# A change to a kernel

A Trainium2 kernel in raw Bass. Each change is traced through the code before it is run; then its result is given, and at the end why.

## The inputs

The reference program's inputs, by name, type and shape:

~~~text
x: float32 [2, 1024, 256]
ctx_1024: float32 [2, 77, 256]
L0_xattn_ln1_w: float32 [256]
L0_xattn_ln1_b: float32 [256]
L0_xattn_ln2_w: float32 [256]
L0_xattn_ln2_b: float32 [256]
L0_xattn_Wq: float32 [256, 1024]
L0_xattn_Wkv: float32 [256, 2048]
L0_xattn_Wo: float32 [1024, 256]
L0_ffn_Wr: float32 [8, 256]
L0_ffn_br: float32 [8]
L0_ffn_W1: float32 [8, 1024, 256]
L0_ffn_b1: float32 [8, 1024]
L0_ffn_W2: float32 [8, 256, 1024]
L0_ffn_b2: float32 [8, 256]
L0_ffn_gamma: float32 [256]
L0_ffn_beta: float32 [256]
L1_xattn_Wq: float32 [256, 256]
L1_xattn_bq: float32 [256]
L1_xattn_Wk: float32 [256, 256]
L1_xattn_bk: float32 [256]
L1_xattn_Wv: float32 [256, 256]
L1_xattn_bv: float32 [256]
L1_xattn_Wo: float32 [256, 256]
L1_xattn_bo: float32 [256]
L1_ffn_Wr: float32 [256, 8]
L1_ffn_router_bias: float32 [8]
L1_ffn_Wg: float32 [4, 256, 128]
L1_ffn_Wu: float32 [4, 256, 128]
L1_ffn_Wd: float32 [4, 128, 256]
L1_ffn_conv_w: float32 [4, 1, 256]
L1_ffn_conv_b: float32 [256]
~~~

## The kernel

This version passes the check below. Parts that the changes do not touch are left out, as marked.

~~~python
from contextlib import ExitStack
import concourse.bass as bass
from concourse import mybir
P = 128
ALU = mybir.AluOpType
ACT = mybir.ActivationFunctionType
AX = mybir.AxisListType
F32 = mybir.dt.float32
F32R = mybir.dt.float32r
U32 = mybir.dt.uint32
BF16 = mybir.dt.bfloat16
F16 = mybir.dt.float16
RMAX = bass.bass_isa.ReduceOp.max
B, T, D = 2, 1024, 256
S = 77
SP = S + 1
NC = D // P
NT = B * T // P
# ... lines 19 to 22 left out
NK = T + SP
NKP = NK + 2
HALF = 512
# ... lines 26 to 33 left out
E0, F0 = 8, 1024
FC = F0 // P
GR = B * T // HALF
# ... lines 37 to 39 left out
H1, D1 = 16, 16
# ... lines 41 to 44 left out
RANDL = (("h", "h"), ("h", "l"), ("l", "h"))
def program(nc, x, ctx, ln1w, ln1b, ln2w, ln2b, wqk0, wv0, wo0, wr, rbias, w1, b1, w2, b2, gb,
            watt, bqk1, bvo1, wgu, wd, convw, convb, out):
    stack = ExitStack()
    with stack:
        def sb(name, shape, dt=F32):
            return stack.enter_context(nc.sbuf_tensor(name, shape, dt))
        def sem(name):
            return stack.enter_context(nc.semaphore(name))
        ps = stack.enter_context(nc.psum_tensor("ps", [P, 8, HALF], F32))
# ... lines 55 to 63 left out
        ident = sb("ident", [P, P])
# ... lines 65 to 69 left out
        def sb0(name, shape, dt=F32):
            return st0.enter_context(nc.sbuf_tensor(name, shape, dt))
# ... lines 72 to 79 left out
        Q = {k: sb0("Q_" + k, [P, T], F32R) for k in "hl"}
        K = {k: sb0("K_" + k, [P, NKP], F32R) for k in "hl"}
# ... lines 82 to 101 left out
        XT = {k: sb("XT_" + k, [P, NC, B, PAD + T], F32R) for k in "hl"}
        wr_raw = sb("wr_raw", [P, 2, NC, E0])
        wrs = {k: sb("wr_" + k, [P, 2, NC, E0], F32R) for k in "hl"}
        rb = sb("rb", [P, 2, E0])
        iota8 = sb("iota8", [P, E0])
        logits = sb("logits", [P, NT, E0])
        top = sb("top", [P, NT, 8])
        topi = sb("topi", [P, NT, 8], U32)
        topf = sb("topf", [P, NT, 2])
        rw = sb("rw", [P, 4, NT])
# ... lines 112 to 125 stand in the diff
        hf = sb1("hf", [P, 2, HALF])
        hs = {k: sb1("h_" + k, [P, 4, HALF], F32R) for k in "hl"}
        st1.close()
# ... lines 129 to 151 stand in the diff
        Q1 = {k: sb2("Q1_" + k, [P, NC, B, T], F32R) for k in "hl"}
        m1 = sb2("m1", [P, B, TB, H1])
        NM = sb2("NM", [H1, B, T], F32R)
        PT1 = sb2("PT1", [P, RING1, HALF])
        PR1 = sb2("PR1", [P, RING1, HALF], F16)
        rs8 = sb2("rs8", [P, TB])
        A1T = {k: sb2("A1T_" + k, [P, NC, HALF], F32R) for k in "hl"}
        st2.close()
        st3 = ExitStack()
        def sb3(name, shape, dt=F32):
            return st3.enter_context(nc.sbuf_tensor(name, shape, dt))
        LT1 = sb3("LT1", [E1, GR, HALF])
        wgu_raw = sb3("wgu_raw", [P, EM, 2, NC, P])
        wgus = {k: sb3("wgu_" + k, [P, EM, 2, NC, P], F32R) for k in "hl"}
        wd_raw = sb3("wd_raw", [P, EM, D])
        wds = {k: sb3("wd_" + k, [P, EM, D], F32R) for k in "hl"}
        cw = sb3("cw", [P, 2, TAPS * NC])
        cwh = sb3("cwh", [P, TAPS * NC], F32R)
        diag = {k: sb3("diag_" + k, [P, TAPS * NC, P], F32R) for k in "hl"}
# ... lines 171 to 174 left out
        gs = {k: sb3("g_" + k, [P, 3, HALF], F32R) for k in "hl"}
        reluY = sb3("reluY", [P, 4, D])
# ... lines 177 to 179 left out
        s_zero = sem("context_cleared")
# ... lines 181 to 225 left out
        s_RT = sem("routing_weights_transposed")
        s_w1_raw, s_w2_raw = sem("w1_loaded"), sem("w2_loaded")
        s_w1, s_w2 = sem("w1_split"), sem("w2_split")
# ... lines 229 to 231 left out
        s_hhi = sem("hidden_hi_ready")
        s_hf = sem("hidden_bank_free")
        s_hlo = sem("hidden_lo_ready")
        s_down = sem("hidden_used")
# ... lines 236 to 241 stand in the diff
        s_a1e = sem("layer1_bank_free")
        s_kd = sem("layer1_key_blocks_hi")
        s_kdl = sem("layer1_key_blocks_lo")
        s_vb, s_vbr = sem("layer1_value_bounds"), sem("layer1_value_bound_ready")
# ... lines 246 to 268 left out
        s_ones = sem("layer1_constants_ready")
        def flat4(t):
            return t[:].rearrange("p a b c -> p (a b c)")
        def flat(t):
            return t[:] if len(t.shape) == 2 else t[:].rearrange(
                "p a b -> p (a b)" if len(t.shape) == 3 else "p a b c -> p (a b c)")
        chain = [0]
        def link(dve, ins):
            chain[0] += 1
            ins.then_inc(s_dve, 1)
            dve.wait_ge(s_dve, chain[0])
        lns = [0]
        def ln_sums(dve, src, t0, n):
            for t in range(t0, t0 + n):
                ins = nc.vector.bn_stats(stats[:, t, :], src[:, t, :])
# ... lines 284 to 294 left out
            nc.vector.tensor_scalar(var, sq, 1.0 / D, EPS, ALU.mult, ALU.add).then_inc(s_var, 1)
        def ln_apply(dve, src, dst, t0, n, last=None):
            lns[0] += 1
            dve.wait_ge(s_rstd, lns[0])
            for t in range(t0, t0 + n):
                ins = nc.vector.tensor_scalar(dst[:, t, :], src[:, t, :], ln_tmp[:, 0, t:t + 1], ln_tmp[:, 4, t:t + 1],
# ... lines 301 to 303 left out
            else:
                ins.then_inc(last, 1)
        def normalise(dve, src, dst, t0, n, last=None):
# ... lines 307 to 343 left out
        tbank = [ps[:, 6, :], ps[:, 7, :]]
# ... lines 345 to 347 left out
        score1 = [ps[0:S, 3, :], ps[0:S, 4, :]]
        pv1 = [ps[:, i, 0:TB * (D1 + 1)].rearrange("p (t d) -> p t d", t=TB) for i in (5, 2)]
        CT_JOB, K_JOB, V_JOB, Q_JOB, NM_JOB, OUT_JOB = 0, 2, 4, 6, 14, 18
        def max1_banks(i):
            a = 3 * (i % 2) if i < TB * NC else 0
            return ps[:, a:a + 2, 0:HC // 2 * SP]
        WA_ORDER = (1, 2, 0, 3)
# ... lines 355 to 362 left out
        A_AT, WO_AT = 1, 3
        M1_AT, M1_MAX, M1_T = 1, 9, 12
        QK_AT, M0_AT, M0_MAX, M0_T = 13, 19, 27, 29
        WQK_AT, WO_SPLIT_AT = 9, 16
# ... lines 367 to 374 stand in the diff
                for k in range(2):
                    emit(2 * i + k, k, i, True)
            for k in range(2):
                emit(E0 - 2 + k, k, E0 // 2 - 1, k == 0)
        block = stack.enter_context(nc.Block())
        @block.sync
        def _(sp):
            sp.wait_ge(s_zero, 1)
            sp.dma_start(C[0:S], ctx.rearrange("b s d -> s b d")).then_inc(s_in, 16)
            sp.dma_start(C[S:SP], ctx[:, S - 1:S, :].rearrange("b s d -> s b d")).then_inc(s_in, 16)
            for i, w in enumerate((ln1w, ln1b, ln2w, ln2b)):
# ... lines 386 to 392 left out
            def stack_head(h):
                r = slice(HD * h, HD * h + HD)
                for dst, src in ((QA[h][0:HD], Q["h"][r]), (QA[h][HD:P], Q["h"][r]), (QB[h][0:HD], Q["l"][r])):
                    sp.dma_start(dst.bitcast(F32), src.bitcast(F32)).then_inc(s_stack[h], 16)
                for dst, src in ((KA[h][0:HD, 0:NK], K["h"][r, 0:NK]), (KA[h][HD:P, 0:NK], K["l"][r, 0:NK]),
                                 (KB[h][0:HD, 0:NK], K["h"][r, 0:NK])):
                    sp.dma_start(dst.bitcast(F32), src.bitcast(F32)).then_inc(s_stack[h], 16)
# ... lines 400 to 430 left out
            for dst, src in ((wr_raw, wr), (rb, rbias.partition_broadcast(P)), (b2s, b2),
                             (gbs, gb.partition_broadcast(P))):
                sp.dma_start(dst[:], src).then_inc(s_in1, 16)
            for k in range(2):
                sp.dma_start(b1e[:, k], b1[k]).then_inc(s_b1e[k], 16)
            sp.dma_start(w1_raw[:], w1[0]).then_inc(s_w1_raw, 16)
            sp.dma_start(w2_raw[:], w2[0]).then_inc(s_w2_raw, 16)
            def load_expert(e):
                sp.wait_ge(s_w1, 2 * FC * e)
                sp.dma_start(w1_raw[:], w1[e] if isinstance(e, int) else w1[bass.ds(e, 1)].squeeze(0)) \
                    .then_inc(s_w1_raw, 16)
# ... lines 442 to 447 stand in the diff
                    e = 2 * i + 2 + k
# ... lines 449 to 461 stand in the diff
            for g in range(GR):
                sp.wait_ge(s_acc1, 4 * EM * (g + 1))
                sp.dma_start(out[g // 2, HALF * (g % 2):HALF * (g % 2) + HALF].rearrange("(t p) d -> p t d", p=P),
                             X[:, 4 * g:4 * g + 4, :]).then_inc(s_out, 16)
            sp.wait_ge(s_out, 16 * GR)
        @block.gpsimd
        def _(pool):
            nc.gpsimd.memset(C[:], 0.0).then_inc(s_zero, 1)
            nc.gpsimd.memset(nhalf[:], -0.5).then_inc(s_const, 1)
            nc.gpsimd.memset(ident[:], 0.0).then_inc(s_const, 1)
# ... lines 472 to 475 left out
            nc.gpsimd.affine_select(out=ident[:], in_=ident[:], compare_op=ALU.not_equal, fill=1.0, base=0,
# ... lines 477 to 480 left out
            def split(raw, parts, loaded, n, done):
                pool.wait_ge(loaded, 16 * n + 16)
                nc.gpsimd.tensor_tensor(flat(parts["h"]), flat(raw), zeros[:, 0:1].to_broadcast([P, flat(raw).shape[1]]),
                                        ALU.add).then_inc(done, 1)
# ... lines 485 to 488 left out
            def latents_lo(k, b, c, h):
# ... lines 490 to 493 left out
                nc.gpsimd.tensor_tensor(lat["l"][:, b, c, cols], latf[:, 0:n],
                                        lat["h"][:, b, c, cols].bitcast(F32), ALU.subtract).then_inc(s_lat_lo, 1)
# ... lines 496 to 503 left out
            nc.gpsimd.tensor_tensor(wv["l"][:, 0], wv_raw[:, 0], wv["h"][:, 0].bitcast(F32), ALU.subtract).then_inc(s_wv, 1)
            split(wo_raw, wo, s_wo_raw, 0, s_wo)
            def turn(b, i, g, nb):
                for s in range(STEPS):
                    if not on_vector(s):
                        m = P if s % KT < TB else S
                        pool.wait_ge(s_exp, STEPS * g + s + 1 + 2)
                        nc.gpsimd.tensor_tensor(PR[0:m, s % RING, :], PT[0:m, s % RING, :], upper(s)[0:m],
                                                ALU.subtract).then_inc(s_rem_pool, 1)
                    if nb is not None and s == WQK_AT:
# ... lines 514 to 520 left out
                    split(wo_raw, wo, s_wo_raw, (PAIRS + 1) * b, s_wo)
            turns(pool, turn, batch=next_batch)
            def split_part(raw, hi, lo, done, n):
                nc.gpsimd.tensor_tensor(hi, raw, zeros[:, 0:1].to_broadcast([P, raw.shape[1]]), ALU.add).then_inc(done, 1)
# ... lines 525 to 530 stand in the diff
                nc.gpsimd.memset(XT[k][:, :, :, 0:PAD].bitcast(F32), 0.0).then_inc(s_const, 1)
            for g in range(GR):
                rstds(pool, 4 * g)
            for f in range(FC):
                for i, (parts, raw, done) in enumerate(((w1s, w1_raw, s_w1), (w2s, w2_raw, s_w2))):
                    pool.wait_ge(s_w0h, 2 * f + i + 1)
                    nc.gpsimd.tensor_tensor(parts["l"][:, 0, f], raw[:, f], parts["h"][:, 0, f].bitcast(F32),
                                            ALU.subtract).then_inc(done, 2)
            def expert(e, k, i, more):
                for u in range(UNITS):
                    n = UNITS * e + u
                    pool.wait_ge(s_hf, n + 1 + 2)
                    nc.gpsimd.tensor_tensor(hs["l"][:, u % 4], hf[:, u % 2], hs["h"][:, u % 4].bitcast(F32),
                                            ALU.subtract).then_inc(s_hlo, 1)
                    if more and u in SPLIT_AFTER:
# ... lines 546 to 551 stand in the diff
                if j == 0:
                    pool.wait_ge(s_down, UNITS * e + 4)
                if f == 0:
                    pool.wait_ge(loaded, 16 * e + 32)
# ... lines 556 to 562 stand in the diff
            nc.gpsimd.memset(hmask[:], 1.0).then_inc(s_const, 1)
            nc.gpsimd.memset(vb[:], 0.0).then_inc(s_const, 1)
            pool.wait_ge(s_const, CONST1 + 5)
            nc.gpsimd.affine_select(out=mask_f[:, 0, :], in_=mask_f[:, 0, :], compare_op=ALU.is_ge, fill=-1e30, base=0,
# ... lines 567 to 569 left out
            nc.gpsimd.affine_select(out=hmask[:], in_=hmask[:], compare_op=ALU.is_ge, fill=0.0, base=0,
                                    pattern=[[-D1, HC]], channel_multiplier=1).then_inc(s_const, 1)
            pool.wait_ge(s_const, CONST1 + 8)
            nc.gpsimd.affine_select(out=hmask[:], in_=hmask[:], compare_op=ALU.is_ge, fill=0.0, base=D1 - 1,
# ... lines 574 to 583 stand in the diff
                    keys = K1["l"][:, c, b * SP:b * SP + SP].bitcast(F32)
                    nc.gpsimd.tensor_tensor(KD["l"][:, b, c], keys.unsqueeze(1).to_broadcast([P, HC, SP]),
                                            hmask[:].unsqueeze(2).to_broadcast([P, HC, SP]), ALU.mult).then_inc(s_kdl, 1)
            pool.wait_ge(s_vb, 1)
            nc.gpsimd.partition_all_reduce(vb[:, 1:2], vb[:, 0:1], P, RMAX).then_inc(s_vbr, 1)
            for k in range(0, K1S, 2):
                pool.wait_ge(s_ex1, k + 1)
                nc.gpsimd.tensor_tensor(PR1[0:S, k % RING1, :], PT1[0:S, k % RING1, :], upper1(k)[0:S],
                                        ALU.subtract).then_inc(s_r1p, 1)
# ... lines 593 to 601 left out
            split_part(flat(wd_raw), flat(wds["h"]), flat(wds["l"]), s_w3, 1)
            for n in range(GR * EM):
                pool.wait_ge(s_ghi, n + 1)
                nc.gpsimd.tensor_tensor(gs["l"][:, n % 3], gated[:, n % 2], gs["h"][:, n % 3].bitcast(F32),
                                        ALU.subtract).then_inc(s_glo, 1)
        @block.scalar
        def _(act):
            act.wait_ge(s_in, 16 * 6)
            for k, (b, c, h) in enumerate(LATJOBS):
# ... lines 611 to 613 left out
                nc.scalar.activation(lat["h"][:, b, c, HALF * h:HALF * h + n], shared[k % 2][:, 0:n], ACT.Identity,
                                     bias=lnp[:, w + 1, c:c + 1], scale=lnp[:, w, c:c + 1]).then_inc(s_lat_hi, 1)
            act.wait_ge(s_wv_raw, 16)
            for c in range(NC):
                nc.scalar.copy(wv["h"][:, c], wv_raw[:, c]).then_inc(s_wvh, 1)
            def round_qk(j, job, bk):
                act.wait_ge(s_job, job + 1)
                dst = (Q["h"][:, 0:HALF], Q["h"][:, HALF:T], K["h"][:, 0:HALF], K["h"][:, HALF:T], K["h"][:, T:NK])[j]
                nc.scalar.copy(dst, bk[:, 0:SP] if j == 4 else bk).then_inc(s_cast, 1)
# ... lines 623 to 637 left out
            def att_hi(job, j):
                act.wait_ge(s_job, job + j + 1)
                nc.scalar.copy(ATT["h"][:, HALF * j:HALF * j + HALF], bank(j)).then_inc(s_cast, 1)
            def turn(b, i, g, nb):
                for s in range(STEPS):
# ... lines 643 to 648 left out
                    if at >= 0 and at % KT == KT - 1:
# ... lines 650 to 652 left out
                        nc.scalar.copy(PVS[:, u % 2], pv_bank).then_inc(s_pvc, 1)
# ... lines 654 to 663 left out
            def flush(b, job, cast):
                for j in range(2):
                    act.wait_ge(s_job, job + j + 1)
                    nc.scalar.copy(ATT["h"][:, HALF * j:HALF * j + HALF], shared[(job + j) % 2]).then_inc(s_cast, 1)
            turns(act, turn, next_batch, flush)
            def group_hi(z, g):
                for k in (2 * g, 2 * g + 1):
                    c, b, h = TJOBS[k]
                    act.wait_ge(s_tj, XJ * z + k + 1)
                    nc.scalar.copy(XT["h"][:, c, b, PAD + HALF * h:PAD + HALF * h + HALF], t_banks(z)[k % 2]) \
                        .then_inc(s_thi, 1)
            def copy_logits(layer, LT):
                for g in range(GR):
                    act.wait_ge(s_rt, GR * layer + g + 1)
                    nc.scalar.copy(LT[:, g, :], tbank[g % 2][0:E0]).then_inc(s_lt, 1)
            for g in range(GR):
                group_hi(0, g)
                for f in (2 * g, 2 * g + 1):
                    for parts, raw, loaded in ((w1s, w1_raw, s_w1_raw), (w2s, w2_raw, s_w2_raw)):
                        act.wait_ge(loaded, 16)
                        nc.scalar.copy(parts["h"][:, 0, f], raw[:, f]).then_inc(s_w0h, 1)
            copy_logits(0, LT0)
# ... lines 686 to 691 stand in the diff
                    n = UNITS * e + u
                    act.wait_ge(s_up, n + 1)
# ... lines 694 to 718 stand in the diff
            def round_out(g):
                for c in range(NC):
                    j = OUT_JOB + 4 * g + c
                    round_job(j, A1T["h"][:, c, :], tbank[j % 2])
            for k in range(K1S):
# ... lines 724 to 726 left out
                nc.scalar.activation(PT1[0:S, k % RING1, :], score1[k % 2], ACT.Exp, scale=D1 ** -0.5).then_inc(s_ex1, 1)
# ... lines 728 to 740 left out
            for n in range(GR * EM):
# ... lines 742 to 748 left out
                nc.scalar.copy(gs["h"][:, n % 3], gated[:, n % 2]).then_inc(s_ghi, 1)
                g, e = divmod(n, EM)
                if e < NC:
# ... lines 752 to 755 left out
                    nc.scalar.activation(convT[:, i % 2], ps[:, 7, :], ACT.Identity, bias=cb[:, e:e + 1]).then_inc(s_convc, 1)
        @block.vector
        def _(dve):
# ... lines 759 to 774 left out
            for k, (b, c, h) in enumerate(LATJOBS):
# ... lines 776 to 783 left out
                nc.vector.tensor_scalar(latf[:, 0:n], shared[k % 2][:, 0:n], lnp[:, w, c:c + 1],
                                        lnp[:, w + 1, c:c + 1], ALU.mult, ALU.add).then_inc(s_lat_f, 1)
# ... lines 786 to 791 left out
            nc.vector.tensor_tensor(wv["l"][:, 1], wv_raw[:, 1], wv["h"][:, 1].bitcast(F32), ALU.subtract).then_inc(s_wv, 1)
# ... lines 793 to 800 left out
            def rest_qk(j, cast, bk):
# ... lines 802 to 804 left out
                part = Q if which == "q" else K
                n = cols.stop - cols.start
                nc.vector.tensor_tensor(part["l"][:, cols], bk[:, 0:n], part["h"][:, cols].bitcast(F32),
                                        ALU.subtract).then_inc(s_jobfree, 1)
# ... lines 809 to 865 left out
            def turn(b, i, g, nb):
                for s in range(STEPS):
                    if s % KT == 1 and s > 1:
                        unit_done(g, s // KT - 1)
                    if on_vector(s + AHEAD - 1) and s + AHEAD - 1 < STEPS:
# ... lines 871 to 873 left out
                        nc.vector.tensor_tensor(PR[0:m, r % RING, :], PT[0:m, r % RING, :], upper(r)[0:m],
                                                ALU.subtract).then_inc(s_rem_dve, 1)
# ... lines 876 to 912 left out
            def group_lo(z, g):
                for k in (2 * g, 2 * g + 1):
# ... lines 915 to 917 left out
                    nc.vector.tensor_tensor(XT["l"][:, c, b, cols], t_banks(z)[k % 2], XT["h"][:, c, b, cols].bitcast(F32),
                                            ALU.subtract).then_inc(s_tfree, 1)
# ... lines 920 to 923 left out
            def top_two(src):
                for t in range(NT):
                    ins = nc.vector.max(top[:, t, :], src[:, t, :])
                link(dve, ins)
                for t in range(NT):
                    ins = nc.vector.max_index(topi[:, t, :], top[:, t, :], src[:, t, :])
                link(dve, ins)
                link(dve, nc.vector.tensor_copy(topf[:], topi[:, :, 0:2]))
                for k in range(2):
                    ins = nc.vector.tensor_tensor(oh[:, k], over_tokens(iota8[:]), over_experts(topf[:, :, k]), ALU.is_equal)
# ... lines 934 to 943 left out
            nc.vector.tensor_tensor(wrs["l"][:], wr_raw[:], wrs["h"][:].bitcast(F32), ALU.subtract).then_inc(s_wr, 1)
# ... lines 945 to 949 left out
            nc.vector.tensor_tensor(rw[:, 0, :], top[:, :, 1], top[:, :, 0], ALU.subtract).then_inc(s_rexp_in, 1)
# ... lines 951 to 954 left out
            for k in range(2):
                ins = nc.vector.tensor_tensor(oh[:, k], oh[:, k], over_experts(rw[:, 2 + k, :]), ALU.mult)
            link(dve, ins)
            nc.vector.tensor_tensor(R[:], oh[:, 0], oh[:, 1], ALU.add).then_inc(s_R, 1)
            def hidden(e, k, u):
# ... lines 960 to 962 left out
                nc.vector.tensor_scalar(hf[:, u % 2], hidden_banks[u % 2], b1e[:, k, u % FC:u % FC + 1], 0.0,
                                        ALU.add, ALU.max).then_inc(s_hf, 1)
            def routed_b2(j):
                dve.wait_ge(s_bt, j + 1)
                if j < 4:
                    nc.vector.tensor_copy(RT[:, 4 * j:4 * j + 4, :],
                                          tbank[j % 2][0:E0].rearrange("p (t q) -> p t q", t=4)).then_inc(s_RT, 1)
                else:
                    yt = Y[:, 2 * (j - 4):2 * (j - 4) + 2, :]
                    nc.vector.tensor_tensor(yt, yt, tbank[j % 2].rearrange("p (t d) -> p t d", t=2), ALU.add) \
                        .then_inc(s_RT, 1)
            def finish_group(g, part):
                ys, xs = Y[:, 4 * g:4 * g + 4, :], X[:, 4 * g:4 * g + 4, :]
# ... lines 976 to 992 stand in the diff
                    if u + UP_AHEAD < UNITS:
                        hidden(e, k, u + UP_AHEAD)
                    elif more:
# ... lines 996 to 1001 stand in the diff
                        finish_group(u // FC - 1, u % FC)
                    if u % FC == FC - 1:
                        if routing:
                            dve.wait_ge(s_RT, 8 if u < B2_UNITS else B2_UNITS)
                        add_group(e, u // FC)
            def add_group(e, g):
                dve.wait_ge(s_down, UNITS * e + FC * (g + 1) + 4)
                for t in range(4):
                    yt = Y[:, 4 * g + t, :]
                    ins = nc.vector.scalar_tensor_tensor(out=yt, in0=acc_banks[g % 2][:, t * D:t * D + D],
                                                         scalar=R[:, 4 * g + t, bass.ds(e, 1)], in1=yt,
                                                         op0=ALU.mult, op1=ALU.add)
                ins.then_inc(s_accfree, 1)
# ... lines 1015 to 1050 stand in the diff
            for b in range(B):
                for c in range(NC):
                    keys = K1["h"][:, c, b * SP:b * SP + SP].bitcast(F32)
                    nc.vector.tensor_tensor(KD["h"][:, b, c], keys.unsqueeze(1).to_broadcast([P, HC, SP]),
                                            hmask[:].unsqueeze(2).to_broadcast([P, HC, SP]), ALU.mult).then_inc(s_kd, 1)
            for i, (b, c, h) in enumerate(QJOBS):
                cols = slice(HALF * h, HALF * h + HALF)
                rest_job(4 + i, Q1["l"][:, c, b, cols], tbank[(Q_JOB + i) % 2], Q1["h"][:, c, b, cols],
                         bqk[:, 0, c:c + 1])
            def max1(i):
                b, t, c = i // (TB * NC), i // NC % TB, i % NC
                dve.wait_ge(s_mx1, i + 1)
                nc.vector.reduce_max(m1[:, b, t, HC * c:HC * c + HC].rearrange("p (a h) -> p a h", a=2),
                                     max1_banks(i).rearrange("p a (h s) -> p a h s", s=SP), AX.X).then_inc(s_m8, 1)
            def max1_rows(b, half):
                j = NM_JOB + 2 * b + half
                dve.wait_ge(s_a1, j + 1)
                nc.vector.tensor_scalar(NM[:, b, HALF * half:HALF * half + HALF], tbank[j % 2][0:H1], -1.0, None,
                                        ALU.mult).then_inc(s_a1e, 1)
            def norm1(n):
                b, h = divmod(n, H1)
                dve.wait_ge(s_pv1, 2 * n + 2)
                nc.vector.reciprocal(rs8[:], pv1[n % 2][:, :, D1]).then_inc(s_rs1, 1)
# ... lines 1074 to 1081 left out
            def add_out1(g, i):
                j = OUT_JOB + 4 * g + 2 + i
                dve.wait_ge(s_a1, j + 1)
                xt = X[:, 4 * g + 2 * i:4 * g + 2 * i + 2, :]
                nc.vector.tensor_tensor(xt, xt, tbank[j % 2].rearrange("p (t d) -> p t d", t=2), ALU.add) \
                    .then_inc(s_a1e, 1)
# ... lines 1088 to 1098 left out
            for b in range(B):
                ins = nc.vector.tensor_scalar(V1["h"][0:S, b, :, 0:D1], V1f[0:S, b], vs1[0:S, 0:1], None, ALU.mult)
# ... lines 1101 to 1105 left out
            for k in range(K1S):
# ... lines 1107 to 1109 left out
                if r % 2 == 1 and r < K1S:
                    dve.wait_ge(s_ex1, r + 1)
                    nc.vector.tensor_tensor(PR1[0:S, r % RING1, :], PT1[0:S, r % RING1, :], upper1(r)[0:S],
                                            ALU.subtract).then_inc(s_r1v, 1)
# ... lines 1114 to 1122 left out
                if k in OUT_LN:
                    g = OUT_LN[k]
                    dve.wait_ge(s_a1e, OUT_JOB + 4 * g + 4)
# ... lines 1126 to 1131 left out
            for g in range(GR // 2, GR):
# ... lines 1133 to 1135 left out
                dve.wait_ge(s_a1e, OUT_JOB + 4 * g + 4)
# ... lines 1137 to 1142 left out
            for k in range(TAPS * NC):
                for i, u in enumerate("hl"):
                    src = cwh[:, k:k + 1].bitcast(F32) if u == "h" else cw[:, 1, k:k + 1]
                    ins = nc.vector.tensor_scalar(diag[u][:, k, :], ident[:], src, None, ALU.mult)
            ins.then_inc(s_w3d, 1)
# ... lines 1148 to 1159 left out
            def own_terms(g):
                ys, xs = Y[:, 4 * g:4 * g + 4, :], X[:, 4 * g:4 * g + 4, :]
                link(dve, nc.vector.tensor_scalar(reluY[:], ys, 0.0, None, ALU.max))
                for t in range(4):
                    ins = nc.vector.scalar_tensor_tensor(out=xs[:, t, :], in0=ys[:, t, :], scalar=rw[:, 1, 4 * g + t:4 * g + t + 1],
                                                         in1=xs[:, t, :], op0=ALU.mult, op1=ALU.add)
                link(dve, ins)
                for t in range(4):
                    ins = nc.vector.scalar_tensor_tensor(out=xs[:, t, :], in0=reluY[:, t, :],
# ... lines 1169 to 1183 left out
            def add1(n):
                g, e = divmod(n, EM)
                for t in range(4):
# ... lines 1187 to 1189 left out
                    ins = nc.vector.scalar_tensor_tensor(out=xt, in0=down_banks[t // 2][:, t % 2 * D:t % 2 * D + D],
# ... lines 1191 to 1203 left out
        def _(pe):
# ... lines 1205 to 1218 left out
            def product(o, pairs, **kw):
                n = len(pairs)
                for k, (l, r) in enumerate(pairs):
                    mm = nc.tensor.matmul(o, l, r, start=(k == 0), stop=(k == n - 1), **kw)
                return mm
# ... lines 1224 to 1361 left out
            def transposes(z, g):
                pe.wait_ge(s_xn, GR * z + g + 1)
                for k in (2 * g, 2 * g + 1):
                    c, b, h = TJOBS[k]
                    if k >= 2:
                        pe.wait_ge(s_tfree, XJ * z + k - 1)
# ... lines 1368 to 1374 stand in the diff
                    mm.then_inc(s_tj, 1)
            def group(u, c, g):
                return XT[u][:, c, g // 2, PAD + HALF * (g % 2):PAD + HALF * (g % 2) + HALF]
            def route(z, layer, LT):
                pe.wait_ge(s_tfree, XJ * z + XJ)
                pe.wait_ge(s_wr, 2)
                for g in range(GR):
                    if g >= 2:
                        pe.wait_ge(s_lt, GR * layer + g - 1)
                    product(tbank[g % 2][0:E0], [(wrs[v][:, layer, c, :], group(u, c, g))
                                                 for c in range(NC) for u, v in RANDL]).then_inc(s_rt, 1)
                pe.wait_ge(s_lt, GR * layer + GR)
                for t in range(NT):
                    mm = nc.tensor.transpose(tbank[0][:, t * E0:t * E0 + E0], LT[:, t // 4, t % 4 * P:t % 4 * P + P],
                                             ident[0:E0, 0:E0])
# ... lines 1390 to 1392 left out
            route(0, 0, LT0)
            def routed_b2(j):
                if j == 0:
                    pe.wait_ge(s_R, 1)
                else:
                    pe.wait_ge(s_RT, 4 if j == 4 else max(1, j - 1))
# ... lines 1399 to 1406 left out
            def up(e, k, u):
                g, f = divmod(u, FC)
                pe.wait_ge(s_hf, UNITS * e + u + 1)
                if g == 0:
                    pe.wait_ge(s_w1, 2 * FC * e + 2 * f + 2)
                product(hidden_banks[u % 2], [(w1s[a][:, k, f, c * P:c * P + P], group(b, c, g))
                                              for c in range(NC) for a, b in RANDL]).then_inc(s_up, 1)
            def down(e, k, u):
                g, f = divmod(u, FC)
                if f == 0:
                    pe.wait_ge(s_accfree, GR * e + g + 1)
                if g == 0:
                    pe.wait_ge(s_w2, 2 * FC * e + 2 * f + 2)
                pe.wait_ge(s_hlo, UNITS * e + u + 1 + 2)
                for t in range(4):
                    o = acc_banks[g % 2][:, t * D:t * D + D]
                    for j, (a, b) in enumerate(RANDL):
                        mm = nc.tensor.matmul(o, hs[a][:, u % 4, t * P:t * P + P], w2s[b][:, k, f, :],
# ... lines 1425 to 1430 stand in the diff
                        up(e, k, u + UP_AHEAD)
                    elif more:
# ... lines 1433 to 1438 stand in the diff
            for u in range(UP_AHEAD):
                up(0, 0, u)
            experts(pe, expert)
            for g in range(GR - 2, GR):
# ... lines 1443 to 1469 stand in the diff
                                         for c in range(NC) for u, v in RANDL]).then_inc(s_a1, 1)
            def max1(i):
                b, t, c = i // (TB * NC), i // NC % TB, i % NC
                if i < TB * NC and i >= 2:
                    pe.wait_ge(s_m8, i - 1)
                elif i >= TB * NC:
                    pe.wait_ge(s_m8, i)
                q = Q1["h"][:, c, b, t * P:t * P + P]
                for a in range(2):
# ... lines 1479 to 1481 left out
                    if t == 0:
                        mm = nc.tensor.matmul(o, ident_r[:], mask4[:].rearrange("p h s -> p (h s)"), start=False, stop=True)
                mm.then_inc(s_mx1, 1)
            def max1_rows(b, half):
                bk = job(NM_JOB + 2 * b + half)
                for t in range(4):
                    mm = nc.tensor.transpose(bk[0:H1, t * P:t * P + P], m1[:, b, 4 * half + t, :], ident[:])
                mm.then_inc(s_a1, 1)
# ... lines 1490 to 1518 left out
            def out_turn(g):
                pe.wait_ge(s_nm1, H1 * (g // 2 + 1))
                for c in range(NC):
                    bk = job(OUT_JOB + 4 * g + c)
                    for t in range(4):
                        mm = nc.tensor.transpose(bk[:, t * P:t * P + P], Y[:, 4 * g + t, c * P:c * P + P], ident[:])
                    mm.then_inc(s_a1, 1)
            def project_out1(g, i):
                pe.wait_ge(s_wa, 4)
                pe.wait_ge(s_a1e, OUT_JOB + 4 * g + 2)
                bk = job(OUT_JOB + 4 * g + 2 + i)
# ... lines 1530 to 1534 left out
                mm.then_inc(s_a1, 1)
            pe.wait_ge(s_a1e, Q_JOB + 4)
# ... lines 1537 to 1542 left out
            pe.wait_ge(s_a1e, NM_JOB + 2)
# ... lines 1544 to 1547 left out
            for k in range(K1S):
                if k + AHEAD == K1S // 2:
                    pe.wait_ge(s_a1e, NM_JOB + 4)
# ... lines 1551 to 1571 left out
            pe.wait_ge(s_a1e, OUT_JOB + 4 * GR)
            route(2, 1, LT1)
            def gate_up(n):
# ... lines 1575 to 1577 left out
                for a, bk in enumerate((gate_banks[n % 2], up_banks[n % 2])):
                    product(bk, [(wgus[u][:, e, a, c, :], group(v, c, g))
                                 for c in range(NC) for u, v in RANDL]).then_inc(s_gu, 1)
# ... lines 1581 to 1661 left out
~~~

## The check

Each version is built for the chip and then run in the instruction-level simulator with its race detector on. The run must end, and the outputs must be finite and agree with the reference within bounds. A version can fail by a data race, a semaphore race, a deadlock, NaN or inf, wrong values, a read of memory that it has not written, or a refusal by the build. The simulator fills memory that was never written with NaN and refuses most reads of bytes that still belong to an earlier tile.

## Change 1, to the kernel above

~~~diff
--- before.py
+++ after.py
@@ -112,14 +112,27 @@
         oh = sb("oh", [P, 2, NT, E0])
         R = sb("R", [P, NT, E0])
         gbs = sb("gbs", [P, 2, D])
+        C1 = sb("C1", [P, B, D])
+        CT = {k: sb("CT_" + k, [P, NC, B, SP], F32R) for k in "hl"}
+        with ExitStack() as early:
+            LT0 = early.enter_context(nc.sbuf_tensor("LT0", [E0, GR, HALF], F32))
+        with ExitStack() as early:
+            RT = early.enter_context(nc.sbuf_tensor("RT", [E0, NT, P], F32))
+        wa = {k: sb("wa_" + k, [P, 4, NC, D], F32R) for k in "lh"}
+        bqk = sb("bqk", [P, 2, NC])
+        bvo_raw = sb("bvo_raw", [1, 2, D])
+        bvo = {k: sb("bvo_" + k, [1, 2, D], F32R) for k in "hl"}
+        ones_row = sb("ones_row", [1, P], F32R)
+        ident_r = sb("ident_r", [P, P], F32R)
+        K1 = {k: sb("K1_" + k, [P, NC, B * SP], F32R) for k in "hl"}
+        V1f = sb("V1f", [P, B, H1, D1])
         st1 = ExitStack()
         def sb1(name, shape, dt=F32):
             return st1.enter_context(nc.sbuf_tensor(name, shape, dt))
-        LT0 = sb1("LT0", [E0, GR, HALF])
-        RT = sb1("RT", [E0, NT, P])
         b2s = sb1("b2s", [E0, D])
         b1e = sb1("b1e", [P, 2, FC])
         w1_raw = sb1("w1_raw", [P, FC, NC * P])
+        wa_raw = w1_raw[:].rearrange("p (w c) d -> p w c d", w=4)
         w2_raw = sb1("w2_raw", [P, FC, D])
         w1s = {k: sb1("w1_" + k, [P, 2, FC, NC * P], F32R) for k in "hl"}
         w2s = {k: sb1("w2_" + k, [P, 2, FC, D], F32R) for k in "hl"}
@@ -129,23 +142,12 @@
         st2 = ExitStack()
         def sb2(name, shape, dt=F32):
             return st2.enter_context(nc.sbuf_tensor(name, shape, dt))
-        C1 = sb2("C1", [P, B, D])
-        CT = {k: sb2("CT_" + k, [P, NC, B, SP], F32R) for k in "hl"}
-        wa_raw = sb2("wa_raw", [P, 4, NC, D])
-        wa = {k: sb2("wa_" + k, [P, 4, NC, D], F32R) for k in "hl"}
-        bqk = sb2("bqk", [P, 2, NC])
-        bvo_raw = sb2("bvo_raw", [1, 2, D])
-        bvo = {k: sb2("bvo_" + k, [1, 2, D], F32R) for k in "hl"}
-        ones_row = sb2("ones_row", [1, P], F32R)
-        ident_r = sb2("ident_r", [P, P], F32R)
         mask_f = sb2("mask_f", [P, 2, P])
         mask = sb2("mask", [P, 2, P], F32R)
         mask4 = sb2("mask4", [P, HC // 2, SP], F32R)
         hmask = sb2("hmask", [P, HC])
         sel = sb2("sel", [H1, H1, SP], F32R)
-        K1 = {k: sb2("K1_" + k, [P, NC, B * SP], F32R) for k in "hl"}
         KD = {k: sb2("KD_" + k, [P, B, NC, HC, SP], F32R) for k in "hl"}
-        V1f = sb2("V1f", [P, B, H1, D1])
         V1 = {k: sb2("V1_" + k, [P, B, H1, D1 + 1], F16) for k in "hl"}
         vb = sb2("vb", [P, 2])
         vs1 = sb2("vs1", [P, 3])
@@ -236,6 +238,7 @@
         s_accfree = sem("output_banks_free")
         s_in2 = sem("layer1_attention_loaded")
         s_wa = sem("layer1_weights_split")
+        s_wa_in = sem("layer1_attention_weights_loaded")
         s_wah = sem("layer1_weights_rounded")
         s_a1 = sem("layer1_bank_full")
         s_a1h = sem("layer1_bank_rounded")
@@ -367,8 +370,10 @@
         UNITS = GR * FC
         UP_AHEAD = 2
         SPLIT_AFTER = {2 + k * (UNITS - 4) // (2 * FC - 1): k for k in range(2 * FC)}
-        TAIL_POWERS = {FC * (g + 1) + p: 4 * g for g in range(GR - 1) for p in (1, 5)}
+        TAIL_POWERS = {FC * (g + 1) + p: 4 * g for g in range(GR - 1) for p in (2, 6)}
         TAIL_T = {FC * (g + 2): g for g in range(GR - 2)}
+        WA_AT = (1, 3, 5, 7)
+        KV_AT = {2: 0, 3: 1, 6: 2, 7: 3, 10: 4, 11: 5}
         B2_UNITS = 12
         def experts(eng, emit):
             with eng.Fori(0, E0 // 2 - 1) as i:
@@ -442,6 +447,11 @@
                 sp.wait_ge(s_w2, 2 * FC * e)
                 sp.dma_start(w2_raw[:], w2[e] if isinstance(e, int) else w2[bass.ds(e, 1)].squeeze(0)) \
                     .then_inc(s_w2_raw, 16)
+            sp.wait_ge(s_zero, 2)
+            sp.dma_start(C1[0:S], ctx.rearrange("b s d -> s b d")).then_inc(s_in2, 16)
+            sp.dma_start(C1[S:SP], ctx[:, S - 1:S, :].rearrange("b s d -> s b d")).then_inc(s_in2, 16)
+            sp.dma_start(bqk[:], bqk1).then_inc(s_in2, 16)
+            sp.dma_start(bvo_raw[:], bvo1).then_inc(s_in2, 16)
             load_expert(1)
             with sp.Fori(0, E0 // 2 - 1) as i:
                 for k in range(2):
@@ -449,13 +459,8 @@
                     load_expert(e)
                     sp.wait_ge(s_hf, UNITS * (e - 1) + 2)
                     sp.dma_start(b1e[:, k], b1[bass.ds(e, 1)].squeeze(0)).then_inc(s_b1e[k], 16)
-            sp.wait_ge(s_accfree, GR * E0 + 2)
-            sp.wait_ge(s_zero, 2)
-            sp.dma_start(C1[0:S], ctx.rearrange("b s d -> s b d")).then_inc(s_in2, 16)
-            sp.dma_start(C1[S:SP], ctx[:, S - 1:S, :].rearrange("b s d -> s b d")).then_inc(s_in2, 16)
-            sp.dma_start(wa_raw[:], watt).then_inc(s_in2, 16)
-            sp.dma_start(bqk[:], bqk1).then_inc(s_in2, 16)
-            sp.dma_start(bvo_raw[:], bvo1).then_inc(s_in2, 16)
+            sp.wait_ge(s_w1, 2 * FC * E0)
+            sp.dma_start(wa_raw, watt).then_inc(s_wa_in, 16)
             sp.wait_ge(s_a1e, OUT_JOB + 4 * GR)
             for dst, src in ((wgu_raw[:], wgu), (wd_raw[:], wd), (cw[:, 0, :], convw), (cb[:], convb)):
                 sp.dma_start(dst, src).then_inc(s_in3, 16)
@@ -525,6 +530,7 @@
                 pool.wait_ge(done, 2 * n + 1)
                 nc.gpsimd.tensor_tensor(lo, raw, hi.bitcast(F32), ALU.subtract).then_inc(done, 1)
             pool.wait_ge(s_jobfree, ATT0_JOBS + 2)
+            nc.gpsimd.memset(C1[:], 0.0).then_inc(s_zero, 1)
             nc.gpsimd.iota(iota8[:], pattern=[[1, E0]], base=0, channel_multiplier=0,
                            allow_small_or_imprecise_dtypes=True).then_inc(s_const, 1)
             for k in "hl":
@@ -546,6 +552,11 @@
                         next_chunk(e, 1 - k, SPLIT_AFTER[u])
                     if not more and u in TAIL_POWERS:
                         rstds(pool, TAIL_POWERS[u])
+                    if not more and u in WA_AT:
+                        w = WA_ORDER[WA_AT.index(u)]
+                        pool.wait_ge(s_wah, WA_AT.index(u) + 1)
+                        nc.gpsimd.tensor_tensor(flat(wa["l"][:, w]), wa_raw[:, w].rearrange("p c d -> p (c d)"), flat(wa["h"][:, w]).bitcast(F32),
+                                                ALU.subtract).then_inc(s_wa, 1)
             def next_chunk(e, place, j):
                 parts, raw, loaded, done = ((w1s, w1_raw, s_w1_raw, s_w1), (w2s, w2_raw, s_w2_raw, s_w2))[j // FC]
                 f = j % FC
@@ -556,7 +567,6 @@
                 split_part(raw[:, f], parts["h"][:, place, f], parts["l"][:, place, f], done, FC * e + FC + f)
             experts(pool, expert)
             pool.wait_ge(s_accfree, GR * E0 + 2)
-            nc.gpsimd.memset(C1[:], 0.0).then_inc(s_zero, 1)
             nc.gpsimd.memset(V1["h"][:, :, :, D1:D1 + 1], 1.0).then_inc(s_const, 1)
             nc.gpsimd.memset(V1["l"][:, :, :, D1:D1 + 1], 0.0).then_inc(s_const, 1)
             nc.gpsimd.memset(mask_f[:], 0.0).then_inc(s_const, 1)
@@ -574,10 +584,6 @@
                                     pattern=[[D1, HC]], channel_multiplier=-1).then_inc(s_const, 1)
             for k in range(2):
                 rstds(pool, 4 * GR - 4)
-            for i, w in enumerate(WA_ORDER):
-                pool.wait_ge(s_wah, i + 1)
-                nc.gpsimd.tensor_tensor(flat(wa["l"][:, w]), flat(wa_raw[:, w]), flat(wa["h"][:, w]).bitcast(F32),
-                                        ALU.subtract).then_inc(s_wa, 1)
             for c in range(NC):
                 pool.wait_ge(s_a1e, K_JOB + c + 1)
                 for b in range(B):
@@ -686,6 +692,17 @@
             act.wait_ge(s_rexp_in, 1)
             nc.scalar.activation(rw[:, 1, :], rw[:, 0, :], ACT.Exp).then_inc(s_rexp, 1)
             act.wait_ge(s_in1, 16 * 4)
+            def round_job(j, dst, src, bias=None):
+                act.wait_ge(s_a1, j + 1)
+                ins = nc.scalar.copy(dst, src) if bias is None else \
+                    nc.scalar.activation(dst, src, ACT.Identity, bias=bias)
+                ins.then_inc(s_a1h, 1)
+            def round_kv(j):
+                c = j % NC
+                if j < K_JOB:
+                    round_job(j, CT["h"][:, c], tbank[j % 2][:, 0:B * SP].rearrange("p (b s) -> p b s", b=B))
+                elif j < V_JOB:
+                    round_job(j, K1["h"][:, c], tbank[j % 2][:, 0:B * SP], bqk[:, 1, c:c + 1])
             def expert(e, k, i, more):
                 act.wait_ge(s_b1e[k], 16 * i + 16)
                 for u in range(UNITS):
@@ -694,25 +711,18 @@
                     act.wait_ge(s_down, n + 1)
                     nc.scalar.activation(hs["h"][:, u % 4], hidden_banks[u % 2], ACT.Relu,
                                          bias=b1e[:, k, u % FC:u % FC + 1]).then_inc(s_hhi, 1)
+                    if not more and u < 4:
+                        act.wait_ge(s_wa_in, 16)
+                        w = WA_ORDER[u]
+                        nc.scalar.copy(wa["h"][:, w], wa_raw[:, w]).then_inc(s_wah, 1)
+                    if not more and u - UP_AHEAD in KV_AT:
+                        round_kv(KV_AT[u - UP_AHEAD])
                     if not more and u - UP_AHEAD in TAIL_T:
                         group_hi(1, TAIL_T[u - UP_AHEAD])
+            act.wait_ge(s_in2, 16 * 4)
             experts(act, expert)
-            act.wait_ge(s_in2, 16 * 5)
-            for w in WA_ORDER:
-                nc.scalar.copy(wa["h"][:, w], wa_raw[:, w]).then_inc(s_wah, 1)
             for g in range(GR - 2, GR):
                 group_hi(1, g)
-            def round_job(j, dst, src, bias=None):
-                act.wait_ge(s_a1, j + 1)
-                ins = nc.scalar.copy(dst, src) if bias is None else \
-                    nc.scalar.activation(dst, src, ACT.Identity, bias=bias)
-                ins.then_inc(s_a1h, 1)
-            for c in range(NC):
-                j = CT_JOB + c
-                round_job(j, CT["h"][:, c], tbank[j % 2][:, 0:B * SP].rearrange("p (b s) -> p b s", b=B))
-            for c in range(NC):
-                j = K_JOB + c
-                round_job(j, K1["h"][:, c], tbank[j % 2][:, 0:B * SP], bqk[:, 1, c:c + 1])
             for i, (b, c, h) in enumerate(QJOBS):
                 j = Q_JOB + i
                 round_job(j, Q1["h"][:, c, b, HALF * h:HALF * h + HALF], tbank[j % 2], bqk[:, 0, c:c + 1])
@@ -976,17 +986,40 @@
                 if part == 0:
                     dve.wait_ge(s_accfree, GR * (E0 - 1) + g + 1 + 2)
                     ln_sums(dve, Y, 4 * g, 4)
-                if part == 1:
+                if part == 2:
                     ln_apply(dve, Y, Y, 4 * g, 4)
-                if part == 2:
+                if part == 3:
                     link(dve, nc.vector.tensor_tensor(ys, ys, gbs[:, 0:1, :].to_broadcast([P, 4, D]), ALU.mult))
-                if part == 3:
                     link(dve, nc.vector.tensor_tensor(ys, ys, gbs[:, 1:2, :].to_broadcast([P, 4, D]), ALU.add))
+                if part == 4:
                     link(dve, nc.vector.tensor_tensor(xs, xs, ys, ALU.add))
-                if part == 4:
                     ln_sums(dve, X, 4 * g, 4)
-                if part == 5:
+                if part == 6:
                     ln_apply(dve, X, Y, 4 * g, 4, s_xn)
+            def rest_job(k, dst, src, hi, bias=None):
+                dve.wait_ge(s_a1h, k + 1)
+                ins = nc.vector.tensor_tensor(dst, src, hi.bitcast(F32), ALU.subtract) if bias is None else \
+                    nc.vector.scalar_tensor_tensor(out=dst, in0=src, scalar=bias, in1=hi.bitcast(F32),
+                                                   op0=ALU.add, op1=ALU.subtract)
+                ins.then_inc(s_a1e, 1)
+            def rest_kv(j):
+                c = j % NC
+                if j < K_JOB:
+                    rest_job(j, CT["l"][:, c], tbank[j % 2][:, 0:B * SP].rearrange("p (b s) -> p b s", b=B),
+                             CT["h"][:, c])
+                elif j < V_JOB:
+                    rest_job(j, K1["l"][:, c], tbank[j % 2][:, 0:B * SP], K1["h"][:, c], bqk[:, 1, c:c + 1])
+                else:
+                    dve.wait_ge(s_a1, j + 1)
+                    nc.vector.tensor_copy(V1f[0:S, j - V_JOB], tbank[j % 2][0:S, 0:D].rearrange("p (h d) -> p h d", h=H1)) \
+                        .then_inc(s_a1e, 1)
+            def constants1():
+                nc.vector.memset(ones_row[:].bitcast(F32), 1.0).then_inc(s_ones, 1)
+                nc.vector.tensor_copy(ident_r[:], ident[:]).then_inc(s_ones, 1)
+                dve.wait_ge(s_in2, 16 * 4)
+                nc.vector.tensor_copy(bvo["h"][:], bvo_raw[:]).then_inc(s_ones, 1)
+                dve.wait_ge(s_ones, 3)
+                nc.vector.tensor_tensor(bvo["l"][:], bvo_raw[:], bvo["h"][:].bitcast(F32), ALU.subtract).then_inc(s_ones, 1)
             def expert(e, k, i, more):
                 routing = isinstance(e, int) and more
                 for u in range(UNITS):
@@ -996,6 +1029,10 @@
                         hidden(e + 1, 1 - k, u + UP_AHEAD - UNITS)
                     if not more and u in TAIL_T:
                         group_lo(1, TAIL_T[u])
+                    if not more and u == 0:
+                        constants1()
+                    if not more and u in KV_AT:
+                        rest_kv(KV_AT[u])
                     if routing and u < B2_UNITS:
                         routed_b2(u)
                     if not more and u >= FC:
@@ -1015,36 +1052,14 @@
             for u in range(UP_AHEAD):
                 hidden(0, 0, u)
             experts(dve, expert)
-            for part in range(6):
+            for part in range(7):
                 finish_group(GR - 1, part)
             for g in range(GR - 2, GR):
                 group_lo(1, g)
-            nc.vector.memset(ones_row[:].bitcast(F32), 1.0).then_inc(s_ones, 1)
-            nc.vector.tensor_copy(ident_r[:], ident[:]).then_inc(s_ones, 1)
             nc.vector.tensor_copy(sel[:], ident[0:H1, 0:H1].unsqueeze(2).to_broadcast([H1, H1, SP])).then_inc(s_ones, 1)
             dve.wait_ge(s_const, CONST1 + 9)
             nc.vector.tensor_copy(mask[:], mask_f[:]).then_inc(s_ones, 1)
             nc.vector.tensor_copy(mask4[:], mask_f[:, 0:1, 0:SP].to_broadcast([P, HC // 2, SP])).then_inc(s_ones, 1)
-            dve.wait_ge(s_in2, 16 * 5)
-            nc.vector.tensor_copy(bvo["h"][:], bvo_raw[:]).then_inc(s_ones, 1)
-            dve.wait_ge(s_ones, 6)
-            nc.vector.tensor_tensor(bvo["l"][:], bvo_raw[:], bvo["h"][:].bitcast(F32), ALU.subtract).then_inc(s_ones, 1)
-            def rest_job(k, dst, src, hi, bias=None):
-                dve.wait_ge(s_a1h, k + 1)
-                ins = nc.vector.tensor_tensor(dst, src, hi.bitcast(F32), ALU.subtract) if bias is None else \
-                    nc.vector.scalar_tensor_tensor(out=dst, in0=src, scalar=bias, in1=hi.bitcast(F32),
-                                                   op0=ALU.add, op1=ALU.subtract)
-                ins.then_inc(s_a1e, 1)
-            for c in range(NC):
-                rest_job(c, CT["l"][:, c], tbank[(CT_JOB + c) % 2][:, 0:B * SP].rearrange("p (b s) -> p b s", b=B),
-                         CT["h"][:, c])
-            for c in range(NC):
-                rest_job(2 + c, K1["l"][:, c], tbank[(K_JOB + c) % 2][:, 0:B * SP], K1["h"][:, c], bqk[:, 1, c:c + 1])
-            for b in range(B):
-                j = V_JOB + b
-                dve.wait_ge(s_a1, j + 1)
-                nc.vector.tensor_copy(V1f[0:S, b], tbank[j % 2][0:S, 0:D].rearrange("p (h d) -> p h d", h=H1)) \
-                    .then_inc(s_a1e, 1)
             dve.wait_ge(s_a1e, V_JOB + B)
             nc.vector.tensor_reduce(vb[0:S, 0:1], V1f[0:S].rearrange("p b h d -> p (b h d)"), AX.X, ALU.max,
                                     apply_absolute_value=True).then_inc(s_vb, 1)
@@ -1368,7 +1383,7 @@
                     elif z == 0:
                         pe.wait_ge(s_jobfree, ATT0_JOBS + 2)
                     elif z == 1:
-                        pe.wait_ge(s_RT, B2_UNITS)
+                        pe.wait_ge(s_a1e, V_JOB + B)
                     for t in range(4):
                         mm = nc.tensor.transpose(t_banks(z)[k % 2][:, t * P:t * P + P],
                                                  Y[:, b * TB + 4 * h + t, c * P:c * P + P], ident[:])
@@ -1425,6 +1440,32 @@
                                               start=(f == 0 and j == 0 and t % 2 == 0), stop=(f == FC - 1 and j == 2),
                                               skip_group_check=True)
                 mm.then_inc(s_down, 1)
+            def job(j):
+                if j >= 2:
+                    pe.wait_ge(s_a1e, j - 1)
+                return tbank[j % 2]
+            def project_kv(j):
+                if j == 0:
+                    pe.wait_ge(s_RT, B2_UNITS)
+                    pe.wait_ge(s_in2, 16 * 4)
+                c = j % NC
+                bk = job(j)
+                if j < K_JOB:
+                    for b in range(B):
+                        mm = nc.tensor.transpose(bk[:, b * SP:b * SP + SP], C1[0:SP, b, c * P:c * P + P], ident[0:SP, 0:SP])
+                elif j < V_JOB:
+                    pe.wait_ge(s_a1e, K_JOB)
+                    pe.wait_ge(s_wa, 1)
+                    mm = product(bk[:, 0:B * SP],
+                                 [(wa[u][:, 1, i, c * P:c * P + P], CT[v][:, i].rearrange("p b s -> p (b s)"))
+                                  for i in range(NC) for u, v in RANDL])
+                else:
+                    pe.wait_ge(s_wa, 2)
+                    pe.wait_ge(s_ones, 4)
+                    mm = product(bk[0:S, 0:D],
+                                 [(CT[u][:, i, j - V_JOB, 0:S], wa[v][:, 2, i, :]) for i in range(NC) for u, v in RANDL]
+                                 + [(ones_row[:, 0:S], bvo[u][:, 0, :]) for u in "hl"])
+                mm.then_inc(s_a1, 1)
             def expert(e, k, i, more):
                 for u in range(UNITS):
                     if u + UP_AHEAD < UNITS:
@@ -1433,6 +1474,8 @@
                         up(e + 1, 1 - k, u + UP_AHEAD - UNITS)
                     if not more and u in TAIL_T:
                         transposes(1, TAIL_T[u])
+                    if not more and u in KV_AT:
+                        project_kv(KV_AT[u])
                     if isinstance(e, int) and more and u < B2_UNITS:
                         routed_b2(u)
                     down(e, k, u)
@@ -1443,27 +1486,6 @@
                 transposes(1, g)
             pe.wait_ge(s_tfree, 16)
             pe.wait_ge(s_ones, 7)
-            pe.wait_ge(s_in2, 16 * 5)
-            def job(j):
-                if j >= 2:
-                    pe.wait_ge(s_a1e, j - 1)
-                return tbank[j % 2]
-            for c in range(NC):
-                bk = job(CT_JOB + c)
-                for b in range(B):
-                    mm = nc.tensor.transpose(bk[:, b * SP:b * SP + SP], C1[0:SP, b, c * P:c * P + P], ident[0:SP, 0:SP])
-                mm.then_inc(s_a1, 1)
-            pe.wait_ge(s_a1e, K_JOB)
-            pe.wait_ge(s_wa, 1)
-            for ic in range(NC):
-                product(job(K_JOB + ic)[:, 0:B * SP],
-                        [(wa[u][:, 1, c, ic * P:ic * P + P], CT[v][:, c].rearrange("p b s -> p (b s)"))
-                         for c in range(NC) for u, v in RANDL]).then_inc(s_a1, 1)
-            pe.wait_ge(s_wa, 2)
-            for b in range(B):
-                product(job(V_JOB + b)[0:S, 0:D],
-                        [(CT[u][:, c, b, 0:S], wa[v][:, 2, c, :]) for c in range(NC) for u, v in RANDL]
-                        + [(ones_row[:, 0:S], bvo[u][:, 0, :]) for u in "hl"]).then_inc(s_a1, 1)
             pe.wait_ge(s_wa, 3)
             for i, (b, ic, h) in enumerate(QJOBS):
                 product(job(Q_JOB + i), [(wa[u][:, 0, c, ic * P:ic * P + P], group(v, c, 2 * b + h))
~~~

### Trace

1. The hunks, in order.
- Allocation: `C1`, `CT`, `wa`, `bqk`, `bvo_raw`, `bvo`, `ones_row`, `ident_r`, `K1`, `V1f` move from `sb2` to `sb`. `LT0` and `RT` get short `early` stacks. `wa_raw` becomes a view of `w1_raw`.
- Semaphore `s_wa_in` is new, and `s_in2` now counts 4 loads.
- Tables: `TAIL_POWERS` (2, 6), `WA_AT`, `KV_AT`.
- Sync: `C1`, `bqk` and `bvo_raw` load before `load_expert(1)`. `watt` loads after `s_w1` reaches 128.
- Pool: the `C1` memset moves early, and the `wa["l"]` subtractions move into the last expert.
- Scalar: `wa["h"]` copies and `round_kv` move into the last expert.
- Vector: `finish_group` parts are renumbered; `constants1` and `rest_kv` move in.
- Tensor: `project_kv` runs at u = 2, 3, 6, 7, 10, 11 on `tbank` (banks 6, 7). The z = 1 transposes wait for `s_a1e` 6.

2. Space while `st1` is live, in bytes. The new residents are C1 2048, CT 2496, wa 16384, bqk 16, bvo_raw 2048, bvo 4096, ones_row 512, ident_r 512, K1 2496, V1f 2048: 32656. `st1` is now b2s 1024, b1e 64, w1_raw 8192, w2_raw 8192, w1s 32768, w2s 32768, hf 4096, hs 16384: 103488. The printed older residents are gbs 2048, ident 512, and wr_raw through R 3936. XT adds about 32.8K (PAD taken as small), and X and Y 32768 by their use as 16 x 256 floats. That comes to about 208.3 thousand bytes. The Trainium skill's SBUF page gives about 208 KiB usable, 212992 bytes, so roughly 4.7 thousand remain. Statistics, `zeros`, `nhalf`, `lnp` and possibly `C` stand in omitted lines and look like 1 to 3 thousand. The sum fits but is tight. `st2` shrinks overall by 8192 with residents counted. `st3` gains 32656 below it; its total depends on `EM` and `TAPS`, which are left out.

3. Do `LT0`, `RT` and `wa["l"]` collide? The order `"lh"` places `wa["l"]` (8192 bytes) where `LT0` (4·512·4 = 8192) and `RT` (16·128·4 = 8192) lay. Vector writes `RT` only after `s_bt`, from PE work that waits `s_R`. `R` comes from logits, which come from the PE transposes that read `LT0`. So `LT0` is dead by then. `RT` is last read by PE for b2 jobs 4 to 11. Vector waits `s_bt` 12 in expert 6, and Pool writes `wa["l"]` in expert 7 after waits on `s_hf`, incremented by Vector much later. This closes.

4. `C1`, `bqk` and `bvo_raw` now sit over layer-0 memory. Pool clears `C1` after `pool.wait_ge(s_jobfree, ATT0_JOBS + 2)`, the release of the last layer-0 output bank, whose matmuls depend on the attention work before them. Sync then does `sp.wait_ge(s_zero, 2)` before its four DMAs, so they are ordered too. Pool does not depend on anything Sync does after that wait, and the initial `w1`, `w2` loads precede it, so no cycle appears. Some of the layer-0 buffers at those bytes are in omitted lines.

5. Is `w1_raw` free for `watt`? Expert 0 adds 8·2 = 16 to `s_w1`. Each later expert adds two per chunk, so 128 means all eight experts are split. Chunks 0 to 7 for expert 7 are split during expert 6, so 128 is reached there. Sync has already issued `load_expert(7)`, which waits only 112. Expert 7 reads `w1s`, not `w1_raw`. The view is `[P, 8, 256] -> [P, 4, 2, 256]`, the old `wa_raw` shape. Scalar waits `s_wa_in` 16 and copies `WA_ORDER[u]` for u = 0..3. Pool at u = 1, 3, 5, 7 waits `s_wah` 1, 2, 3, 4 with the matching w.

6. What overwrites `wa_raw` afterwards? `mask`, `mask4`, `hmask`, `sel` and part of `KD` in `st2` cover `w1_raw`. Vector writes `sel` without a direct wait on `s_wa`. Pool's last read, u = 7, precedes its `hs["l"]` for u = 8. PE `down(8)` waits `s_hlo`, and Vector's `add_group` for g = 1 waits `s_down` through unit 15. Each Q7 core runs its own share in order, by the Trainium skill's GPSIMD page, and completion requires all eight, so `s_hlo` of unit 8 implies the earlier subtraction is finished. Scalar's reads are ordered through `s_wah`. Pool's mask writes come after `s_accfree` 34. This closes.

7. Bank and semaphore counts for the six jobs. Job 0 waits `s_RT` 12, the full b2 count, and `s_in2` 64. Job 1 has its own bank. Job 2 waits `s_a1e` 1, then 2, then `s_wa` 1. Job 3 waits 2. Job 4 waits 3, `s_wa` 2, `s_ones` 4. Job 5 waits 4. Scalar raises `s_a1h` four times, and the first Q rest waits `s_a1h` 5, matching `rest_job(4 + i)`. Vector raises `s_a1e` six times. The transposes at u = 16 wait for 6, so banks 6 and 7 are released. Q jobs wait `s_tfree` 16.

8. Deadlock at the first trip? PE u = 2: `up(4)`, `project_kv(0)`, `down(2)`. Scalar at u = 4 needs `up(4)` and `down(0)`, then rounds job 0. Vector at u = 2 performs `hidden(4)`, then waits `s_a1h` 1. PE's `down(2)` needs `hidden(2)`, done at Vector u = 0. No cycle.

9. Middle trip. PE u = 6 needs `s_a1e` 2, from Vector u = 3, which needs Scalar u = 5, which needs `up(5)` (PE u = 3) and `down(1)`. Job 2's rounding at Scalar u = 8 needs `up(8)`, issued before the job. PE u = 7: Scalar u = 9 needs `up(9)` and `down(5)`. Vector u = 7 finishes `rest_kv(3)` before `add_group` waits for `down(7)`. Last trip: jobs 4 and 5 need no rounding, so Vector waits only on `s_a1` 5 and 6.

10. `finish_group` for g = 0: part 0 at u = 8, apply at 10, gains at 11, add and sums at 12, apply at 14. Pool runs `rstds` at 10 and 14, after `hidden(10)` (Vector u = 8) and `hidden(14)`, issued in Vector u = 12 before the sums. `s_xn` follows at 14, ahead of PE u = 16. Keys reach 30 for g = 2, inside 32 units. The two gain operations are linked, and so is the add before `ln_sums`. The final loop is `range(7)`, so part 6 still runs.

11. `s_ones`: `constants1` gives 4 with its own wait at 3, then `sel`, `mask`, `mask4` make 7, which PE awaits. All come from Vector. `bqk` is covered for Scalar by `act.wait_ge(s_in2, 16 * 4)` and for Vector inside `constants1` at u = 0, before `rest_kv(2)`. `V1f` is read after `s_a1e` 6. Pool's low key blocks wait `s_a1e` 3 and 4.

12. Weighing. No data or semaphore fault was found. The riskiest new access is the `watt` DMA into `w1_raw`, closed by `sp.wait_ge(s_w1, 2 * FC * E0)`. The remaining doubt is SBUF space, near the limit with some sizes left out, followed by omitted layer-0 lifetimes. The forecast is a pass.

Verdict before the run: it passes the check (chance of passing: 82 in 100).

### Result

The version passed the check.

## Why change 1 passed

A near version failed with a data race:

~~~text
RaceCondition: Single-core race (core 0)
WRITE(h_h) without proper synchronization with prior op WRITE(wa_raw) that updates layer1_attention_loaded to 48, but this WRITE only waited on layer1_attention_loaded >= 0. The prior op is SDMA packets on HWDGE queue of SP (qSPDynamicHW) engines 0,1,2,3,4,5,6,7,8,9,10,11,12,13,14,15 (#279 on engine 0).
Prior Instruction I-236 :  SP DMACopy out=[dt.float32@wa_raw_set:[[2048, 128], [1, 2048]]] in=[dt.float32@watt_set:[[2048, 128], [1, 2048]]] queue=qSPDynamicHW mode=Copy oob_is_err=True cce_op=AluOpType.bypass single_packet=False ant_dge_precooked=True  update:S[layer1_attention_loaded]+=16
[cut]
~~~

From that version to this one (the hunks that bear on the fault; 4 others are left out):

~~~diff
--- before.py
+++ after.py
@@ -113,13 +113,25 @@
         R = sb("R", [P, NT, E0])
         gbs = sb("gbs", [P, 2, D])
+        C1 = sb("C1", [P, B, D])
+        CT = {k: sb("CT_" + k, [P, NC, B, SP], F32R) for k in "hl"}
+        with ExitStack() as early:
+            LT0 = early.enter_context(nc.sbuf_tensor("LT0", [E0, GR, HALF], F32))
+        with ExitStack() as early:
+            RT = early.enter_context(nc.sbuf_tensor("RT", [E0, NT, P], F32))
+        wa = {k: sb("wa_" + k, [P, 4, NC, D], F32R) for k in "lh"}
+        bqk = sb("bqk", [P, 2, NC])
+        bvo_raw = sb("bvo_raw", [1, 2, D])
+        bvo = {k: sb("bvo_" + k, [1, 2, D], F32R) for k in "hl"}
+        ones_row = sb("ones_row", [1, P], F32R)
+        ident_r = sb("ident_r", [P, P], F32R)
+        K1 = {k: sb("K1_" + k, [P, NC, B * SP], F32R) for k in "hl"}
+        V1f = sb("V1f", [P, B, H1, D1])
         st1 = ExitStack()
         def sb1(name, shape, dt=F32):
             return st1.enter_context(nc.sbuf_tensor(name, shape, dt))
-        with ExitStack() as early:
-            LT0 = early.enter_context(nc.sbuf_tensor("LT0", [E0, GR, HALF], F32))
-        RT = sb1("RT", [E0, NT, P])
         b2s = sb1("b2s", [E0, D])
         b1e = sb1("b1e", [P, 2, FC])
         w1_raw = sb1("w1_raw", [P, FC, NC * P])
+        wa_raw = w1_raw[:].rearrange("p (w c) d -> p w c d", w=4)
         w2_raw = sb1("w2_raw", [P, FC, D])
         w1s = {k: sb1("w1_" + k, [P, 2, FC, NC * P], F32R) for k in "hl"}
@@ -147,15 +159,4 @@
         rs8 = sb2("rs8", [P, TB])
         A1T = {k: sb2("A1T_" + k, [P, NC, HALF], F32R) for k in "hl"}
-        C1 = sb2("C1", [P, B, D])
-        CT = {k: sb2("CT_" + k, [P, NC, B, SP], F32R) for k in "hl"}
-        wa_raw = sb2("wa_raw", [P, 4, NC, D])
-        wa = {k: sb2("wa_" + k, [P, 4, NC, D], F32R) for k in "hl"}
-        bqk = sb2("bqk", [P, 2, NC])
-        bvo_raw = sb2("bvo_raw", [1, 2, D])
-        bvo = {k: sb2("bvo_" + k, [1, 2, D], F32R) for k in "hl"}
-        ones_row = sb2("ones_row", [1, P], F32R)
-        ident_r = sb2("ident_r", [P, P], F32R)
-        K1 = {k: sb2("K1_" + k, [P, NC, B * SP], F32R) for k in "hl"}
-        V1f = sb2("V1f", [P, B, H1, D1])
         st2.close()
         st3 = ExitStack()
@@ -238,4 +239,5 @@
         s_in2 = sem("layer1_attention_loaded")
         s_wa = sem("layer1_weights_split")
+        s_wa_in = sem("layer1_attention_weights_loaded")
         s_wah = sem("layer1_weights_rounded")
         s_a1 = sem("layer1_bank_full")
@@ -449,5 +451,4 @@
             sp.dma_start(C1[0:S], ctx.rearrange("b s d -> s b d")).then_inc(s_in2, 16)
             sp.dma_start(C1[S:SP], ctx[:, S - 1:S, :].rearrange("b s d -> s b d")).then_inc(s_in2, 16)
-            sp.dma_start(wa_raw[:], watt).then_inc(s_in2, 16)
             sp.dma_start(bqk[:], bqk1).then_inc(s_in2, 16)
             sp.dma_start(bvo_raw[:], bvo1).then_inc(s_in2, 16)
@@ -459,4 +460,6 @@
                     sp.wait_ge(s_hf, UNITS * (e - 1) + 2)
                     sp.dma_start(b1e[:, k], b1[bass.ds(e, 1)].squeeze(0)).then_inc(s_b1e[k], 16)
+            sp.wait_ge(s_w1, 2 * FC * E0)
+            sp.dma_start(wa_raw, watt).then_inc(s_wa_in, 16)
             sp.wait_ge(s_a1e, OUT_JOB + 4 * GR)
             for dst, src in ((wgu_raw[:], wgu), (wd_raw[:], wd), (cw[:, 0, :], convw), (cb[:], convb)):
@@ -710,6 +713,5 @@
                                          bias=b1e[:, k, u % FC:u % FC + 1]).then_inc(s_hhi, 1)
                     if not more and u < 4:
-                        if u == 0:
-                            act.wait_ge(s_in2, 16 * 5)
+                        act.wait_ge(s_wa_in, 16)
                         w = WA_ORDER[u]
                         nc.scalar.copy(wa["h"][:, w], wa_raw[:, w]).then_inc(s_wah, 1)
~~~

It holds because `watt` no longer arrives early in memory that layer 0 still uses. `wa_raw` is a view of `w1_raw`, and Sync issues the load only after `sp.wait_ge(s_w1, 2 * FC * E0)`. That is 128: all eight experts' `w1` chunks are split, so `w1_raw` is free while expert 7 reads `w1s`. Scalar then does `act.wait_ge(s_wa_in, 16)` before copying.

The near version had `wa_raw` among the last tensors of `sb2`, whose bytes `st1` also uses. It loaded `wa_raw` third on `s_in2`, before `load_expert(1)`. The message names that DMA, I-236, as the one raising `layer1_attention_loaded` to 48, and a later write of `h_h` that waited only for 0. That write is likely Scalar's Relu into `hs["h"]`. Scalar's `act.wait_ge(s_in2, 16 * 5)` stood in the last expert only, so the expert loop wrote `h_h` unordered with the DMA. The rule comes from the message: the write of a DMA that Sync issues and a later engine write to shared bytes need a wait between them.

The other early-loaded tensors, `C1`, `bqk` and `bvo_raw`, now lie in `sb`, below `st1`, so the expert buffers do not share their bytes. Before the change all five loads waited for `sp.wait_ge(s_accfree, GR * E0 + 2)`, which protected them.

On a chip. No chip run of this version is shown, and a pass in the simulator leaves that open.

The trace in hindsight. The forecast was right. Step 5 decided it: 16 increments per expert, 128 for eight, with `load_expert(7)` needing 112. Step 12 names the same line.
Step 4 is false at "Pool does not depend on anything Sync does after that wait". `load_expert(1)` follows the wait, and Pool needs it through `pool.wait_ge(loaded, 16 * e + 32)`. No cycle arises because Pool's `C1` memset comes before that wait.
The space sum in step 2 rested on omitted sizes, and step 4's layer-0 lifetimes on omitted lines. The pass settles both for the check: the buffers fit and no race is reported.

To carry over. When a load is moved earlier into memory that scoped stacks share, find every buffer still live on those bytes and the wait that orders its last use before the DMA. A wait placed only in the last expert does not cover writes made in the earlier ones.
